# A change to a kernel

A Trainium2 kernel in raw Bass. Each change is traced through the code before it is run; then its result is given, and at the end why.

## The inputs

From the reference program:

~~~python
kernel_name = 'mk_sandwich_d1_jaxref_r8_24f7d8'
_drawn_inputs = setup_inputs
def setup_inputs(seed: int=0):
    np.random.seed(seed)
    _w = jnp.asarray
    def _L0_attn_setup():
        import jax, jax.numpy as jnp
        import numpy as np
        DILATION_RATE = 4
        SEGMENT_SIZE = 64
        key = jax.random.key(seed)
        x = jax.random.normal(key, (4, 1024, 128), dtype=jnp.float32)
        return {'x': x}
    _L0_attn_in = _L0_attn_setup()
    def _L0_ffn_setup():
        import math
        import jax, jax.numpy as jnp
        import numpy as np
        B, T, D, H, E, K, S = (4, 512, 128, 256, 16, 2, 2)
        ROUTE_SCALE = 1.0
        def _swiglu(x, w1, w3, w2):
            return jax.nn.silu(x @ w1) * (x @ w3) @ w2
        key = jax.random.key(seed)
        ks = jax.random.split(key, 9)
        s = 0.02
        return {'x': jax.random.normal(ks[0], (B, T, D), jnp.float32), 'gate_w': jax.random.normal(ks[1], (D, E), jnp.float32) * s, 'gate_b': jnp.zeros((E,), jnp.float32), 'ew1': jax.random.normal(ks[2], (E, D, H), jnp.float32) * s, 'ew3': jax.random.normal(ks[3], (E, D, H), jnp.float32) * s, 'ew2': jax.random.normal(ks[4], (E, H, D), jnp.float32) * s, 'sw1': jax.random.normal(ks[5], (S, D, H), jnp.float32) * s, 'sw3': jax.random.normal(ks[6], (S, D, H), jnp.float32) * s, 'sw2': jax.random.normal(ks[7], (S, H, D), jnp.float32) * s}
    _L0_ffn_in = _L0_ffn_setup()
    _d = {'L0_attn_x': _L0_attn_in['x'], 'L0_ffn_gate_w': _L0_ffn_in['gate_w'], 'L0_ffn_gate_b': _L0_ffn_in['gate_b'], 'L0_ffn_ew1': _L0_ffn_in['ew1'], 'L0_ffn_ew3': _L0_ffn_in['ew3'], 'L0_ffn_ew2': _L0_ffn_in['ew2'], 'L0_ffn_sw1': _L0_ffn_in['sw1'], 'L0_ffn_sw3': _L0_ffn_in['sw3'], 'L0_ffn_sw2': _L0_ffn_in['sw2']}
    _x0 = _d['L0_attn_x']
    _d['L0_attn_x'] = jax.random.normal(jax.random.fold_in(jax.random.key(seed), 1), (4, 512, 128), dtype=_x0.dtype)
    del _x0
    return _d
def setup_inputs(seed=0):
    import zlib
    import numpy as np
    out = dict(_drawn_inputs(seed))
    spreads = {'L0_ffn_gate_b': (0.0, 0.1)}
    factors = {}
    for name, (base, spread) in spreads.items():
        noise = np.random.default_rng([zlib.crc32(name.encode()), seed]).standard_normal(out[name].shape)
        drawn = base * np.exp(spread * noise) if base else spread * noise
        out[name] = jnp.asarray(drawn.astype(out[name].dtype))
    for name, factor in factors.items():
        out[name] = (out[name] * factor).astype(out[name].dtype)
    return out
~~~

## The kernel

This version passes the check below. Parts that the changes do not touch are left out, as marked.

~~~python
from contextlib import ExitStack
import concourse.bass as bass
import numpy as np
from concourse import mybir
B, T, D, E, H, S = 4, 512, 128, 16, 256, 2
N = B * T
NT = N // 128
CAP = 320
CH = 8
CW = N // CH
HB = H // 128
SLOT_ROWS = (128, 128, 64)
# ... lines 13 to 19 stand in the diff
SCALED = (1, 2)
UNROLLED = 8
BY_SCALAR = 2
# ... lines 23 to 38 stand in the diff
    p = np.arange(128)
    c[:, C_ID:C_ID + 128] = np.eye(128)
    same = p[:, None] // CH == p[None, :] // CH
    c[:, C_BLOCK:C_BLOCK + 128] = same
# ... lines 43 to 56 stand in the diff
    for k in range(3):
# ... lines 58 to 63 stand in the diff
    f32, bf16, f16, i32 = mybir.dt.float32, mybir.dt.bfloat16, mybir.dt.float16, mybir.dt.int32
    ALU, ACT, AX = mybir.AluOpType, mybir.ActivationFunctionType, mybir.AxisListType.X
    v, s_, g_ = nc.vector, nc.scalar, nc.gpsimd
    ctx = ExitStack()
    with ctx:
        def sb(name, shape, dt=f32):
            return ctx.enter_context(nc.sbuf_tensor(name, shape, dt))
        def sem(name):
            return ctx.enter_context(nc.semaphore(name))
        htab = nc.dram_tensor("htab", [N + 1, HW], f32).ap()
        ytab = nc.dram_tensor("ytab", [2 * N, D], f32).ap()
        def tiled(ap):
            v = ap.rearrange("(a q rp r2) d -> r2 rp q a d", q=64, rp=2, r2=2)
            return [[v[r2][rp] for rp in range(2)] for r2 in range(2)]
        def tiles(buf):
            v = buf[:, :, :].rearrange("p (a rp) d -> p rp a d", rp=2)
            return [[v[64 * r2:64 * r2 + 64, rp] for rp in range(2)] for r2 in range(2)]
# ... lines 81 to 88 stand in the diff
        ones = sb("ones", [128, 2])
        zeros = sb("zeros", [128, 512])
        idle = sb("idle", [128, 512], bf16)
        bn = [sb(f"bn{k}", [128, NT, 6]) for k in range(4)]
        mv = [sb(f"mv{k}", [128, NT, 2]) for k in range(4)]
        var = [sb(f"var{k}", [128, NT]) for k in range(4)]
# ... lines 95 to 100 left out
        lg = sb("lg", [128, NT, E])
        mx = sb("mx", [128, NT])
        ex = sb("ex", [128, NT, E])
        sc = sb("sc", [128, NT, E])
# ... lines 105 to 118 stand in the diff
        act = sb("act", [128, E])
        rank = sb("rank", [128, E])
        used = sb("used", [128, E])
        at_place = sb("at_place", [128, E])
        lval = sb("lval", [128, 1])
        lspread = sb("lspread", [128, E], bf16)
        elist = sb("elist", [128, E])
# ... lines 126 to 144 stand in the diff
        tied = sb("tied", [128, CW])
        rem = sb("rem", [128, 1])
        offs = sb("offs", [128, 2])
        off = sb("off", [128, 1])
        gstart = sb("gstart", [128, 1])
        R = sb("R", [128, CW + 1], f16)
        Dl = sb("Dl", [128, CW + 1], f16)
        w1s = sb("w1s", [128, S, H])
# ... lines 153 to 160 stand in the diff
        idx = sb("idx", [128, AHEAD, 3], i32)
        ne1 = sb("ne1", [128, AHEAD, 3])
        dst = sb("dst", [128, AHEAD, 3], i32)
# ... lines 164 to 167 left out
        w3e = sb("w3e", [128, AHEAD, H])
        w2e = sb("w2e", [128, AHEAD, HB, D])
        xgT = sb("xgT", [128, 2, CAP])
# ... lines 171 to 183 stand in the diff
            return slice(8 * (b % 2) + b // 2, 8 * (b % 2) + 8, 2) if last else slice(4 * b, 4 * b + 4)
        def group_tiles(b, last=False):
            return range(NT)[group(b, last)]
        def attended_pair(t):
            return bank[4 + (t // 2) % 4][:, 0:2 * (D + 2)].rearrange("p (t d) -> p t d", t=2)
# ... lines 189 to 192 left out
        def load_x(eng, r2):
            for half_ in range(2):
                a = CH // 2 * half_
                for rp in range(2):
                    eng.dma_start(tiles(xs_in)[r2][rp][:, a:a + CH // 2], tiled(x)[r2][rp][:, a:a + CH // 2]).then_inc(s_x[half_], 16)
        s_id, s_const, s_w, s_bias = sem("identity_loaded"), sem("constants_loaded"), sem("weights_loaded"), sem("bias_loaded")
        s_x = [sem("x_first_half_loaded"), sem("x_second_half_loaded")]
        s_zero, s_pad, s_hw = sem("zeros_set"), sem("pad_row_written"), sem("htab_written")
        s_half, s_set = sem("half_set"), sem("fills_set")
        s_var = [sem(f"var{k}_ready") for k in range(4)]
        s_r = [sem(f"rstd{k}_ready") for k in range(4)]
        s_sh1, s_idle, s_xnv = sem("attn_shift_ready"), sem("idle_set"), sem("xn_by_vector_ready")
        s_hv, s_scaled = sem("last_h_ready"), sem("attention_scaled")
        s_last = sem("last_tiles_ready")
        s_fin4 = sem("last_result_ready")
        s_xn, s_xt, s_xtc = sem("xn_ready"), sem("x_transposed"), sem("xT_copied")
        s_sc, s_ex, s_pv, s_x1 = sem("scores_ready"), sem("probs_ready"), sem("attn_ready"), sem("x1_ready")
        s_h, s_ht, s_htc, s_lg = sem("h_ready"), sem("h_transposed"), sem("hT_copied"), sem("logits_ready")
        s_lmx, s_gex = sem("logits_centred"), sem("gate_exp_ready")
        s_h1 = sem("choices_in_h")
# ... lines 213 to 219 stand in the diff
        s_ge, s_G, s_tok = sem("slots_compared"), sem("prefix_rows_ready"), sem("tokens_of_slots")
        s_wl = [sem(f"expert_weights{k}_loaded") for k in range(AHEAD)]
        s_gat = [sem(f"rows{k}_gathered") for k in range(AHEAD)]
        s_sct = [sem("rows_scattered_even"), sem("rows_scattered_odd")]
        s_idx, s_dst = sem("index_copied"), sem("destinations_ready")
        s_gt, s_gtc = sem("gathered_transposed"), sem("gathered_T_copied")
        s_eu, s_es, s_eg, s_ed, s_yc = (sem("expert_up_done"), sem("expert_silu_done"), sem("expert_gu_done"),
                                        sem("expert_down_done"), sem("expert_out_copied"))
        s_y1 = sem("expert_first_tile_copied")
        s_yl = [sem("y_of_even_tiles_loaded"), sem("y_of_odd_tiles_loaded")]
        s_y3 = sem("last_choices_added")
# ... lines 231 to 237 stand in the diff
                    body(i + k, k % AHEAD)
                    if k + 1 < UNROLLED:
                        from_(i, k + 1)
            with eng.Fori(start, E - UNROLLED + 1 + start, UNROLLED) as i:
# ... lines 242 to 247 left out
        def load_results(eng, r2):
            for rp in range(2):
                eng.dma_start(tiles(y)[r2][rp], tiled(ytab[:, :])[r2][rp]).then_inc(s_yl[rp], 16)
        def store(eng, g, r2):
            eng.wait_ge(s_fin, g + 1) if g < B - 1 else eng.wait_ge(s_fin4, 1)
            a = group(g, True).start // 2
            eng.dma_start(tiled(out)[r2][g // 2][:, a:a + 4], tiles(res)[r2][g // 2][:, a:a + 4]).then_inc(s_out, 16)
# ... lines 255 to 258 left out
        def _(sp):
# ... lines 260 to 271 left out
            for r2 in range(2):
                for rp in range(2):
                    sp.dma_start(tiled(htab[0:N, :])[r2][rp], tiles(h)[r2][rp]).then_inc(s_hw, 16)
            sp.wait_ge(s_list, 1)
            n = in_use(sp)
            def load_weights(j, k):
                e = sp.value_load(elist_i[0:1, bass.ds(j, 1)], min_val=0, max_val=E - 1)
                sp.wait_ge(s_ed, j + 1 - AHEAD + START)
                sp.dma_start(w1e[:, k], ew1[bass.ds(e, 1)].rearrange("o d h -> d (o h)")).then_inc(s_wl[k], 16)
                sp.dma_start(w3e[:, k], ew3[bass.ds(e, 1)].rearrange("o d h -> d (o h)")).then_inc(s_wl[k], 16)
                sp.dma_start(w2e[:, k], ew2[bass.ds(e, 1)].rearrange("o (k p) d -> p (o k) d", p=128)).then_inc(s_wl[k], 16)
# ... lines 283 to 288 left out
            sp.wait_ge(s_out, 128)
        @block.gpsimd
        def _(pool):
# ... lines 292 to 298 stand in the diff
                seen = (3 if k == 3 else 2) * b
                pool.wait_ge(s_var[k], b + 1)
                g_.tensor_tensor(rstd[k][:, q], var[k][:, q], half[:], ALU.pow).then_inc(s_r[k], 1)
                if shifted:
                    pool.wait_ge(s_r[k], seen + 1)
                    g_.tensor_tensor(shift[k][:, q], nmean[k][:, q], rstd[k][:, q], ALU.mult).then_inc(s_r[k], 1)
# ... lines 305 to 308 left out
                    normalise(1, b, False)
                if b:
                    normalise(2, b - 1, True)
# ... lines 312 to 318 stand in the diff
            pool.wait_ge(s_zero, 1)
            for k in range(8):
# ... lines 321 to 331 stand in the diff
            n = in_use(pool)
            last_token, last_result = pool.to_reg(N), pool.to_reg(2 * N - 1)
            def gather(j, k):
                pool.wait_ge(s_gt, j + 1 - AHEAD + START)
                pool.wait_ge(s_dst, j + 1 - AHEAD + START)
                pool.wait_ge(s_tok, j + 1 + START)
                g_.tensor_copy(idx[:, k], tokf[:, bass.ds(3 * j, 3)]).then_inc(s_idx, 1)
# ... lines 339 to 345 left out
            def scatter(j, k):
                this = pool.compute_val(j + 1 + START)
                pool.wait_ge(s_sct[0], ZEROED)
                pool.wait_ge(s_dst, this)
                pool.wait_ge(s_y1, this)
# ... lines 351 to 376 left out
        def _(ac):
# ... lines 378 to 401 left out
            def copy_hT(b):
                ac.wait_ge(s_ht, b + 1)
                s_.activation(hT[:, 512 * b:512 * b + 512], bank[b % 2][:, :], ACT.Identity).then_inc(s_htc, 1)
            norm_x(0), norm_x(1), copy_xT(0), copy_xT(1), exponentials(0), exponentials(1), copy_xT(2)
            copy_xT(3), exponentials(2), exponentials(3)
            def gate_exponentials(part_):
                ac.wait_ge(s_lmx, part_ + 1)
                q = slice(4 * GATE_PARTS[part_][0], 4 * GATE_PARTS[part_][1])
                s_.activation(ex[:, q, :], sc[:, q, :], ACT.Exp).then_inc(s_gex, 1)
            ac.wait_ge(s_w, 64)
            s_.activation(w2m[:], w2s[:], ACT.Identity, scale=1.0 / S).then_inc(s_w2m, 1)
            def scale_attended(b):
                ac.wait_ge(s_r[1], b + 1)
                for t in group_tiles(b):
                    ins = s_.activation(x1[:, t, :], attended(t)[:, 0:D], ACT.Identity, scale=rstd[1][:, t:t + 1])
                    if t % 2:
                        ins.then_inc(s_scaled, 1)
            scale_attended(1), norm_h(0), scale_attended(2), copy_hT(0), norm_h(1), copy_hT(1)
            norm_h(2), copy_hT(2), copy_hT(B - 1)
# ... lines 421 to 432 stand in the diff
                s_.activation(xgT[:, k % 2], bank[0][:, 0:CAP], ACT.Identity).then_inc(s_gtc, 1)
            def hidden(j, k):
                for hb in range(HB):
                    ac.wait_ge(s_eu, 2 * j + hb + 1)
                    s_.activation(sile[:, hb], bank[G_BANK[hb]][:, 0:CAP], ACT.Silu).then_inc(s_es, 1)
            def weigh(j, k):
                ac.wait_ge(s_ed, j + 1 + START)
                ac.wait_ge(s_sct[k % 2], 24 * (j - k % 2) + ZEROED)
                ac.wait_ge(s_dst, j + 1 + START)
                for m, rows in enumerate(SLOT_ROWS):
                    last = s_.activation(ye[0:rows, k % 2, m], bank[6][0:rows, 128 * m:128 * m + 128], ACT.Identity,
                                         scale=wslot[0:rows, k, m:m + 1])
                    if m == 0:
                        last.then_inc(s_y1, 1)
                last.then_inc(s_yc, 1)
# ... lines 448 to 468 left out
        def _(dv):
            done = [0]
            def link(ins):
                done[0] += 1
                ins.then_inc(s_v, 1)
                dv.wait_ge(s_v, done[0])
            def mark(ins):
                done[0] += 1
                ins.then_inc(s_v, 1)
                return done[0]
# ... lines 479 to 578 left out
            def biased(part_):
                q, logits, over_experts = part_of(part_)
                dv.wait_ge(s_v, wrote["divided", part_])
                wrote["biased", part_] = mark(v.tensor_tensor(sc[:, q, :], sc[:, q, :],
                                                              over_tiles(bias[:], len(range(NT)[q])), ALU.add))
            def best(part_):
                dv.wait_ge(s_v, wrote["biased", part_])
# ... lines 586 to 588 left out
            def picked(part_, tiles_):
                dv.wait_ge(s_v, wrote["best", part_])
# ... lines 591 to 594 left out
            largest(1), biased(0), centred(1), best(0)
            summed(1), picked(0, range(0, 4)), inverted(1), picked(0, range(4, 8)), divided(1)
            picked(0, range(8, 12)), biased(1), best(1)
# ... lines 598 to 685 stand in the diff
            link(v.tensor_tensor_scan(tied[:], one, ties[:], 0.0, ALU.mult, ALU.add))
            dv.wait_ge(s_eqt, 1)
            v.tensor_scalar(rem[:], bank[6][:, 0:1], -1.0, float(CAP), ALU.mult, ALU.add)
            link(v.tensor_copy(offs[:], bank[6][:, 2:4]))
            v.tensor_scalar(off[:], offs[:, 1:2], rem[:, 0:1], offs[:, 0:1], ALU.min, ALU.add)
            link(v.tensor_scalar(tied[:], tied[:], offs[:, 1:2], rem[:, 0:1], ALU.add, ALU.min))
            v.scalar_tensor_tensor(R[:, 0:CW], aboves[:], offs[:, 0:1], tied[:], ALU.add, ALU.add).then_inc(s_R, 1)
            link(v.tensor_tensor(gstart[:], off[:], cst[:, C_GBASE:C_GBASE + 1], ALU.add))
            dv.wait_ge(s_list, 1)
            def compare(j, k):
                dv.wait_ge(s_G, j - 1 + START)
                v.tensor_scalar(ge[:, k], cst[:, C_IOTA:C_IOTA + 384], of_slot(e320, j), gstart[:, 0:1],
                                ALU.add, ALU.is_ge).then_inc(s_ge, 1)
            def tokens(j, k):
                dv.wait_ge(s_G, j + 1 + START)
                dv.wait_ge(s_tok, j + START)
                for m in range(3):
                    prefix = bank[P_BANK[k][m]]
                    last = v.tensor_scalar(junk[:, m], prefix[:, 0:CW], cst[:, C_SLOT + m:C_SLOT + m + 1],
                                           prefix[:, CW:CW + 1], ALU.is_le, ALU.add,
                                           accum_out=tokf[:, bass.ds(3 * j + m, 1)])
# ... lines 707 to 718 left out
            steps = done[0]
            def expert(j, k):
                dv.wait_ge(s_gat[k], loaded(j, k))
                v.tensor_scalar(ne1[:, k], xg[:, k, :, D], of_slot(elist, j), None, ALU.not_equal)
                v.tensor_tensor(wdiff[:, k], xg[:, k, :, D + 2], xg[:, k, :, D + 1], ALU.subtract).then_inc(s_v, 3)
                dv.wait_ge(s_v, steps + 6 * j + 3)
                v.tensor_tensor(wdiff[:, k], wdiff[:, k], ne1[:, k], ALU.mult).then_inc(s_v, 3)
                dv.wait_ge(s_v, steps + 6 * j + 6)
                dv.wait_ge(s_yc, j + 1 - AHEAD + START)
                v.tensor_tensor(wslot[:, k], wdiff[:, k], xg[:, k, :, D + 1], ALU.add)
                dv.wait_ge(s_sct[k % 2], 24 * (j - k % 2) + 48 - 24 * AHEAD + ZEROED)
                dv.wait_ge(s_tok, n + START)
                v.scalar_tensor_tensor(dst[:, k], ne1[:, k], float(N), tokf[:, bass.ds(3 * j, 3)],
                                       ALU.mult, ALU.add).then_inc(s_dst, 1)
                for hb in range(HB):
# ... lines 734 to 739 stand in the diff
            def residual(b):
                q = group(b, True)
                dv.wait_ge(s_n4, b + 1)
                v.tensor_tensor(res[:, q, :], total[:, q, :], x1[:, q, :], ALU.add).then_inc(s_fin, 1)
# ... lines 744 to 746 left out
            v.tensor_tensor(y[:, q, :], y[:, q, :], y[:, NT + q.start:NT + q.stop:2, :], ALU.add).then_inc(s_y3, 1)
            end_stats(2), end_stats(3), residual(0), residual(1)
            dv.wait_ge(s_r[3], 3 * B - 2)
            for i, t in enumerate(group_tiles(B - 1, True)):
                v.scalar_tensor_tensor(total[:, t, :], bank[SUM_BANK[B - 1]][:, 128 * i:128 * i + 128],
                                       rstd[3][:, t:t + 1], x1[:, t, :], ALU.mult, ALU.add).then_inc(s_last, 1)
            residual(2)
        @block.tensor
        def _(pe):
            t_ = nc.tensor
            def keep_clock(bank_, times):
                for _i in range(times):
                    t_.matmul(bank[bank_][:], idle[:, 0:128], idle[:], start=True, stop=True)
# ... lines 760 to 768 left out
            def scores(b):
# ... lines 770 to 772 left out
                for t in range(4):
                    xt = xnT[:, 4 * b + t, :]
# ... lines 775 to 789 left out
            def gate(b):
                pe.wait_ge(s_htc, b + 1)
                part_ = b // 3
                for t in range(4 * b, 4 * b + 4):
                    at = E * (t - 4 * GATE_PARTS[part_][0])
# ... lines 795 to 806 left out
            keep_clock(3, 4)
            pe.wait_ge(s_w, 64)
            for b in range(B):
                transpose_h(b)
                keep_clock(3, 4 if b < 2 else 2)
# ... lines 812 to 872 stand in the diff
                pe.wait_ge(s_ge, j + 1)
                pe.wait_ge(s_tok, j - 1 + START)
                for m in range(3):
                    last = t_.matmul(bank[P_BANK[k % 2][m]][:, 0:CW + 1], ge[:, k % 2, 128 * m:128 * m + 128], Dl[:],
                                     start=True, stop=True)
                last.then_inc(s_G, 1)
            def prefixes_and_clock(j, k):
# ... lines 880 to 887 stand in the diff
                pe.wait_ge(s_gtc, j + START)
                for m, rows in enumerate(SLOT_ROWS):
                    last = t_.transpose(bank[0][:, 128 * m:128 * m + rows], xg[0:rows, k, m, 0:D],
                                        ident[0:rows, 0:rows])
                last.then_inc(s_gt, 1)
            def expert_up(j, k):
                pe.wait_ge(s_wl[k], loaded(j, k))
                pe.wait_ge(s_gtc, j + 1 + START)
                pe.wait_ge(s_eg, 2 * j + START)
# ... lines 897 to 900 left out
            def expert_down(j, k):
                pe.wait_ge(s_yc, j + START)
                for hb in range(HB):
                    pe.wait_ge(s_eg, 2 * j + hb + 1 + START)
# ... lines 905 to 908 left out
                last.then_inc(s_ed, 1)
            pe.wait_ge(s_tok, n + START)
            transpose_gathered(0, 0)
            def expert(j, k):
                expert_up(j, k)
                with pe.If(j + 1 < n):
# ... lines 915 to 926 stand in the diff
                    pe.wait_ge(s_yl[g // 2], 32)
                else:
                    pe.wait_ge(s_y3, 1)
# ... lines 930 to 955 left out
~~~

## The check

Each version is built for the chip and then run in the instruction-level simulator with its race detector on. The run must end, and the outputs must be finite and agree with the reference within bounds. A version can fail by a data race, a semaphore race, a deadlock, NaN or inf, wrong values, a read of memory that it has not written, or a refusal by the build. The simulator fills memory that was never written with NaN and refuses most reads of bytes that still belong to an earlier tile.

## Change 1, to the kernel above

~~~diff
--- before.py
+++ after.py
@@ -13,7 +13,11 @@
 HW = 132
 EPS = 1e-5
 UNASSIGNED = -1.0e38
-ROUNDS = 8
+BITS = (5, 5, 6, 5, 5, 6)
+SHIFT = tuple(32 - sum(BITS[:k + 1]) for k in range(len(BITS)))
+PAIRS = 2 * NT
+HALF_UPS = 32
+BEFORE_SEARCH = 13
 SU = S * HB
 ZEROED = 64
 AHEAD = 4
@@ -23,16 +27,14 @@
 START = 4
 C_ID, C_BLOCK, C_BEFORE, C_DELTA = 0, 128, 256, 384
 C_IOTA = 512
-C_CAND = C_IOTA + 384
-C_STEP = C_CAND + 3 * (2 * ROUNDS)
-C_FIRST = C_STEP + 2 * ROUNDS
-C_EIX = C_FIRST + 3
+C_EIX = C_IOTA + 384
 C_PLACE = C_EIX + E
 C_SPREAD = C_PLACE + 1
 C_SLOT = C_SPREAD + E
 C_GBASE = C_SLOT + 3
 C_CBASE = C_GBASE + 1
-C_PAD = C_CBASE + 1
+C_ROWS = C_CBASE + 1
+C_PAD = C_ROWS + 128
 C_ALL = C_PAD + HW
 def constants():
     c = np.zeros((128, C_ALL), np.float32)
@@ -43,14 +45,6 @@
     c[:, C_BEFORE:C_BEFORE + 128] = same & (p[:, None] < p[None, :])
     c[:, C_DELTA:C_DELTA + 128] = np.eye(128) - np.eye(128, k=1)
     c[:, C_IOTA:C_IOTA + 384] = np.arange(384)
-    for k in range(2 * ROUNDS):
-        c[:, C_STEP + k] = 4 ** (ROUNDS - 1 - k % ROUNDS) * (65536 if k < ROUNDS else 1)
-    for half_ in range(2):
-        for k in range(ROUNDS):
-            r = half_ * ROUNDS + k
-            following = c[0, C_STEP + r + 1] * np.arange(1, 4) if k < ROUNDS - 1 else np.zeros(3)
-            c[:, C_CAND + 3 * r:C_CAND + 3 * r + 3] = following - c[0, C_STEP + r]
-    c[:, C_FIRST:C_FIRST + 3] = 4 ** (ROUNDS - 1) * np.arange(1, 4)
     c[:, C_EIX:C_EIX + E] = np.arange(E)
     c[:, C_PLACE] = p // CH + 1
     c[:, C_SPREAD:C_SPREAD + E] = p[:, None] == CH * np.arange(E)
@@ -58,6 +52,7 @@
         c[:, C_SLOT + k] = p + 128 * k
     c[:, C_GBASE] = CAP * (p // CH)
     c[:, C_CBASE] = CW * (p % CH)
+    c[:E, C_ROWS:C_ROWS + 128] = p[None, :] // CH == np.arange(E)[:, None]
     c[:, C_PAD + D] = -1.0
     return c
 def build(nc, x, gate_w, gate_b, ew1, ew3, ew2, sw1, sw3, sw2, consts, out):
@@ -81,8 +76,8 @@
         cst = sb("cst", [128, C_ALL])
         xs_in = sb("x_in", [128, NT, D])
         xn = sb("xn", [128, NT, D + 2])
-        xnT = sb("xnT", [128, NT, 128])
-        P = sb("P", [128, NT, 128])
+        y = sb("y", [128, 2 * NT, D])
+        xnT, P = y[:, 0:NT, :], y[:, NT:2 * NT, :]
         x1 = sb("x1", [128, NT, D])
         h = sb("h", [128, NT, HW])
         hT = sb("hT", [128, NT * 128])
@@ -105,14 +100,35 @@
         inv = sb("inv", [128, NT])
         top = sb("top", [128, NT, 8])
         pick = sb("pick", [128, NT, 8], mybir.dt.uint32)
-        oh1 = sb("oh1", [128, NT, E])
-        oh2 = sb("oh2", [128, NT, E])
+        ohp = sb("ohp", [128, PAIRS, E], bf16)
+        prod = sb("prod", [128, PAIRS, E])
+        kv = sb("kv", [128, PAIRS])
+        key = sb("key", [128, PAIRS])
+        flip = sb("flip", [128, PAIRS], i32)
+        code = sb("code", [128, PAIRS], i32)
+        digit_i = sb("digit_i", [128, len(BITS), PAIRS], i32)
+        digit = sb("digit", [128, len(BITS), PAIRS, 2], bf16)
+        levels = sb("levels", [128, 64], bf16)
+        reached = sb("reached", [128, 2, PAIRS * 64], bf16)
+        masked = sb("masked", [128, PAIRS, E], bf16)
+        same = sb("same", [128, PAIRS, E], bf16)
+        found = sb("found", [E, len(BITS)], bf16)
+        junk_d = sb("junk_d", [E, 2, 64])
+        past = sb("past", [E, 1])
+        room = sb("room", [E, 1])
+        id16 = sb("id16", [E, E], bf16)
+        rows_of = sb("rows_of", [E, 3, 128], bf16)
+        upper_i = sb("upper_i", [128, 1], i32)
+        upper = sb("upper", [128, 1], i32)
+        sign_i = sb("sign_i", [128, 1], i32)
+        unflip = sb("unflip", [128, 1], i32)
+        lower_i = sb("lower_i", [128, 1], i32)
+        limit = sb("limit", [128, 1], i32)
         asg = sb("asg", [128, NT, E], bf16)
         bias = sb("bias", [128, E])
         gw = sb("gw", [128, E])
         wmP = sb("wmP", [128, 2, E, CH])
         onesb = sb("onesb", [128, 128], bf16)
-        blockb = sb("blockb", [128, 128], bf16)
         beforef = cst[:, C_BEFORE:C_BEFORE + 128]
         deltah = sb("deltah", [128, 128], f16)
         ident = cst[:, C_ID:C_ID + 128]
@@ -126,19 +142,8 @@
         e320 = sb("e320", [128, E + AHEAD])
         elist_i = sb("elist_i", [128, E + 1], i32)
         K = sb("K", [128, CW])
-        m32 = sb("m32", [128, CW], i32)
-        s32 = sb("s32", [128, CW], i32)
-        part = sb("part", [128, 2, CW], i32)
-        hi = sb("hi", [128, CW])
-        lo = sb("lo", [128, CW])
-        key2 = sb("key2", [128, CW])
-        assigned = sb("assigned", [128, CW])
         junk = sb("junk", [128, 3, CW])
         above = sb("above", [128, CW])
-        cand = sb("cand", [128, 3])
-        cnt = sb("cnt", [128, 3], bf16)
-        step = sb("step", [128, 1])
-        moves = sb("moves", [128, 3, 4])
         tot = sb("tot", [128, 2])
         ties = sb("ties", [128, CW])
         aboves = sb("aboves", [128, CW])
@@ -153,8 +158,7 @@
         w3s = sb("w3s", [128, S, H])
         w2s = sb("w2s", [128, S * HB, D])
         w2m = sb("w2m", [128, S * HB, D])
-        sil = sb("sil", [128, 2, 512])
-        upc = sb("upc", [128, 2, 512])
+        upc = sb("upc", [128, 4 * SU, 512])
         gu = sb("gu", [128, 4 * SU, 512])
         ge = sb("ge", [128, 2, 384], f16)
         tokf = sb("tokf", [128, 3 * (E + AHEAD + 1)])
@@ -171,13 +175,12 @@
         sile = sb("sile", [128, HB, CAP])
         gue = sb("gue", [128, HB, CAP])
         ye = sb("ye", [128, 2, 3, D])
-        y = sb("y", [128, 2 * NT, D])
         total = sb("total", [128, NT, D])
         res = xs_in
         bank = [ctx.enter_context(nc.psum_tensor(f"bank{i}", [128, 512], f32)) for i in range(8)]
         P_BANK = ((0, 1, 2), (3, 5, 6))
         G_BANK, U_BANK = (1, 2), (3, 5)
-        SG_BANK, SU_BANK = (0, 1), (3, 5)
+        UP_BANK = [(0, 1, 3, 5)[u % 4] if u < BEFORE_SEARCH + len(BITS) - 1 else (4, 7)[u % 2] for u in range(HALF_UPS)]
         GATE_PARTS, GATE_BANK = ((0, 3), (3, 4)), (2, 4)
         SUM_BANK = (4, 0, 7, 1)
         def group(b, last=False):
@@ -213,7 +216,9 @@
         s_nct = sem("expert_counts_ready")
         s_lval, s_spread, s_list = sem("list_values_ready"), sem("list_spread"), sem("list_ready")
         s_wm, s_kt = sem("masked_logits_ready"), sem("expert_major_ready")
-        s_cnt, s_tot = sem("counts_ready"), sem("totals_ready")
+        s_reach, s_cnt, s_found = sem("levels_reached"), sem("counts_ready"), sem("digit_found")
+        s_bc, s_same, s_thr = sem("digit_broadcast"), sem("matches_ready"), sem("threshold_rows_ready")
+        s_tables = sem("small_tables_ready")
         s_up, s_sil, s_gu, s_w2m = sem("shared_up_done"), sem("shared_silu_done"), sem("shared_gu_done"), sem("mean_w2_ready")
         s_eq, s_eqt, s_R, s_D, s_Dc = (sem("ties_counted"), sem("tie_totals"), sem("rows_ready"), sem("differences_ready"),
                                        sem("differences_copied"))
@@ -231,7 +236,7 @@
         s_sum = sem("result_summed")
         s_n4, s_fin, s_out = sem("result_normed"), sem("result_ready"), sem("out_written")
         s_v, s_dv = sem("vector_step"), sem("vector_end_step")
-        counts_from_start = (s_sil, s_gu, s_gt, s_dst, s_yc, s_y1, s_gtc, s_eg, s_ed, s_tok, s_G)
+        counts_from_start = (s_gt, s_dst, s_yc, s_y1, s_gtc, s_eg, s_ed, s_tok, s_G)
         def places(eng, n, body, start=0):
             def from_(i, k):
                 with eng.If(i + k < n):
@@ -292,7 +297,7 @@
             pool.memset(half[:], -0.5).then_inc(s_half, 1)
             pool.memset(zeros[:], 0.0).then_inc(s_zero, 1)
             g_.memset(xn[:, :, D:D + 2], 1.0)
-            g_.memset(P[:], 0.0).then_inc(s_set, 1)
+            g_.memset(P, 0.0).then_inc(s_set, 1)
             pool.wait_ge(s_half, 1)
             def normalise(k, b, shifted):
                 q = group(b, k == 3)
@@ -312,7 +317,11 @@
             pool.wait_ge(s_r[1], B)
             g_.tensor_tensor(shift[1][:], mv[1][:, :, 0], rstd[1][:], ALU.mult).then_inc(s_sh1, 1)
             pool.wait_ge(s_const, 16)
-            g_.tensor_copy(blockb[:], cst[:, C_BLOCK:C_BLOCK + 128])
+            g_.tensor_copy(levels[:], cst[:, C_IOTA + 2:C_IOTA + 66])
+            for m in range(3):
+                g_.tensor_scalar(rows_of[:, m], cst[0:E, C_ROWS:C_ROWS + 128], float(1 << SHIFT[m] - 16), None, ALU.mult)
+            pool.wait_ge(s_id, 16)
+            g_.tensor_copy(id16[:], ident[0:E, 0:E]).then_inc(s_tables, 1)
             g_.tensor_copy(deltah[:], cst[:, C_DELTA:C_DELTA + 128])
             g_.memset(onesb[:], 1.0)
             g_.memset(ones[:], 1.0).then_inc(s_set, 1)
@@ -321,11 +330,6 @@
                 pool.dma_start(ytab[N // 4 * k:N // 4 * (k + 1), :].rearrange("(p r) d -> p (r d)", p=128),
                                zeros[:, :]).then_inc(s_sct[k % 2], 16)
             g_.memset(xg[:], 0.0)
-            with pool.Fori(0, 4) as c:
-                for k in range(SU):
-                    pool.wait_ge(s_sil, c * SU + k + 1 + START)
-                    g_.tensor_tensor(gu[:, bass.ds(c * SU + k, 1), :].rearrange("p o n -> p (o n)"), sil[:, k % 2], upc[:, k % 2],
-                                     ALU.mult).then_inc(s_gu, 1)
             pool.wait_ge(s_sct[1], ZEROED)
             pool.wait_ge(s_pad, 16)
             pool.wait_ge(s_list, 1)
@@ -421,12 +425,13 @@
             gate_exponentials(0)
             gate_exponentials(1)
             s_.preload_act_table(ACT.Silu)
-            with ac.Fori(0, 4) as c:
-                for k in range(SU):
-                    ac.wait_ge(s_up, c * SU + k + 1)
-                    ac.wait_ge(s_gu, c * SU + k - 1 + START)
-                    s_.activation(sil[:, k % 2], bank[SG_BANK[k % 2]][:], ACT.Silu)
-                    s_.activation(upc[:, k % 2], bank[SU_BANK[k % 2]][:], ACT.Identity).then_inc(s_sil, 1)
+            def activate_up(u):
+                at, half_ = u // 2, slice(256 * (u % 2), 256 * (u % 2) + 256)
+                ac.wait_ge(s_up, u + 1)
+                s_.activation(gu[:, at, half_], bank[UP_BANK[u]][:, 0:256], ACT.Silu)
+                s_.activation(upc[:, at, half_], bank[UP_BANK[u]][:, 256:512], ACT.Identity).then_inc(s_sil, 1)
+            for u in range(HALF_UPS):
+                activate_up(u)
             n = in_use(ac)
             def copy_gathered(j, k):
                 ac.wait_ge(s_gt, j + 1 + START)
@@ -598,88 +603,108 @@
             link(picked(1, range(12, 16)))
             dv.wait_ge(s_const, 16)
             eix = over_tiles(cst[:, C_EIX:C_EIX + E], NT)
-            v.tensor_tensor(oh1[:], eix, pick[:, :, 0:1].broadcast_to([128, NT, E]), ALU.is_equal)
-            link(v.tensor_tensor(oh2[:], eix, pick[:, :, 1:2].broadcast_to([128, NT, E]), ALU.is_equal))
-            link(v.scalar_tensor_tensor(asg[:], oh1[:], -0.5, oh2[:], ALU.add, ALU.add))
+            for c in range(2):
+                last = v.tensor_tensor(ohp[:, NT * c:NT * c + NT, :], eix, pick[:, :, c:c + 1].broadcast_to([128, NT, E]),
+                                       ALU.is_equal)
+            link(last)
+            for c in range(2):
+                last = v.tensor_tensor(prod[:, NT * c:NT * c + NT, :], ohp[:, NT * c:NT * c + NT, :], lg[:], ALU.mult)
+            link(last)
+            link(v.tensor_reduce(kv[:], prod[:], AX, ALU.add))
+            link(v.tensor_scalar(key[:], kv[:], 0.0, None, ALU.add))
+            link(v.tensor_scalar(flip[:], key[:, :].bitcast(i32), 31, -2147483648, ALU.arith_shift_right, ALU.bitwise_or))
+            link(v.tensor_tensor(code[:], key[:, :].bitcast(i32), flip[:], ALU.bitwise_xor))
+            def extract(ks):
+                for k in ks:
+                    last = v.tensor_scalar(digit_i[:, k], code[:], SHIFT[k], (1 << BITS[k]) - 1, ALU.logical_shift_right,
+                                           ALU.bitwise_and)
+                link(last)
+                q = slice(ks[0], ks[-1] + 1)
+                twice = digit_i[:, q, :].rearrange("p k (n o) -> p (k n) o", o=1).broadcast_to([128, PAIRS * len(ks), 2])
+                link(v.tensor_scalar(digit[:, q].rearrange("p k n o -> p (k n) o"), twice, 1.0, None, ALU.add))
+            def reach(k):
+                n_levels = 1 << BITS[k]
+                of_pair = digit[:, k].rearrange("p n (j o) -> p n j o", j=1).broadcast_to([128, PAIRS, n_levels // 2, 2])
+                level = levels[:, 0:n_levels].rearrange("p (n j o) -> p n j o", n=1, o=2).broadcast_to(
+                    [128, PAIRS, n_levels // 2, 2])
+                v.tensor_tensor(reached[:, k % 2, 0:PAIRS * n_levels].rearrange("p (n j o) -> p n j o", n=PAIRS, o=2),
+                                of_pair, level, ALU.is_ge).then_inc(s_reach, 1)
+            def mask(k):
+                of_pair = digit[:, k].rearrange("p n (j o) -> p n j o", j=1).broadcast_to([128, PAIRS, E // 2, 2])
+                before = ohp if k == 0 else same
+                link(v.tensor_tensor(masked[:, :, :].rearrange("p n (j o) -> p n j o", o=2),
+                                     before[:, :, :].rearrange("p n (j o) -> p n j o", o=2), of_pair, ALU.mult))
+            def counts(k):
+                return bank[6][0:E, 0:1 << BITS[k]]
+            def find(k):
+                dv.wait_ge(s_cnt, k + 1)
+                v.tensor_scalar(junk_d[:, 0, 0:1 << BITS[k]], counts(k), room[:, 0:1] if k else float(CAP), None,
+                                ALU.is_ge, ALU.add, accum_out=found[:, k:k + 1]).then_inc(s_found, 1)
+            def leave(k):
+                dv.wait_ge(s_found, k + 1)
+                link(v.scalar_tensor_tensor(junk_d[:, 1, 0:1 << BITS[k]], cst[0:E, C_IOTA:C_IOTA + (1 << BITS[k])],
+                                            found[:, k:k + 1], counts(k), ALU.is_equal, ALU.mult, accum_out=past[:, 0:1]))
+                if k:
+                    link(v.tensor_tensor(room[:], room[:], past[:], ALU.subtract))
+                else:
+                    link(v.tensor_scalar(room[:], past[:], -1.0, float(CAP), ALU.mult, ALU.add))
+            def match(k):
+                dv.wait_ge(s_bc, k + 1)
+                of_expert = bank[7][:, 0:E].rearrange("p (n e) -> p n e", n=1).broadcast_to([128, NT, E])
+                for c in range(2):
+                    q = slice(NT * c, NT * c + NT)
+                    v.scalar_tensor_tensor(same[:, q, :], masked[:, q, :], -1.0, of_expert, ALU.add,
+                                           ALU.is_equal).then_inc(s_same, 1)
+                dv.wait_ge(s_same, 2 * k + 2)
+            extract((0,))
+            dv.wait_ge(s_tables, 1)
+            reach(0)
+            mask(0)
+            extract((1, 2, 3, 4, 5))
+            reach(1)
+            find(0), leave(0), match(0), mask(1)
+            for m in range(2):
+                v.tensor_copy(h[:, :, D + 1 + m], kv[:, NT * m:NT * m + NT])
+            v.memset(h[:, :, D + 3], 0.0)
+            v.tensor_copy(h[:, :, D], pick[:, :, 0]).then_inc(s_h1, 1)
+            link(v.scalar_tensor_tensor(asg[:], ohp[:, 0:NT, :], -0.5, ohp[:, NT:PAIRS, :], ALU.add, ALU.add))
             for rp in range(2):
                 last = v.scalar_tensor_tensor(wmP[:, rp, :, :].rearrange("p e c -> p c e"), asg[:, rp::2, :], -2 * UNASSIGNED,
                                               lg[:, rp::2, :], ALU.mult, ALU.min)
             last.then_inc(s_wm, 1)
-            v.tensor_tensor(oh1[:], oh1[:], lg[:], ALU.mult)
-            weighed = mark(v.tensor_tensor(oh2[:], oh2[:], lg[:], ALU.mult))
+            find(1), leave(1), match(1), mask(2), reach(2)
             dv.wait_ge(s_kt, 1)
             by_token = "p (q rp r2) -> p rp r2 q"
-            kt = bank[7][:, 0:CW]
-            key_in = mark(v.tensor_scalar(K[:, :].rearrange(by_token, rp=2, r2=2),
-                                          kt.rearrange("p (rp r2 q) -> p rp r2 q", rp=2, r2=2), 0.0, None, ALU.add))
-            dv.wait_ge(s_v, weighed)
-            v.tensor_reduce(h[:, :, D + 1], oh1[:], AX, ALU.add)
-            dv.wait_ge(s_v, key_in)
-            sign = mark(v.tensor_scalar(m32[:], K[:, :].bitcast(i32), 31, 2147483647, ALU.arith_shift_right, ALU.bitwise_and))
-            v.tensor_reduce(h[:, :, D + 2], oh2[:], AX, ALU.add)
-            dv.wait_ge(s_v, sign)
-            ordered = mark(v.tensor_tensor(s32[:], K[:, :].bitcast(i32), m32[:], ALU.bitwise_xor))
-            v.memset(h[:, :, D + 3], 0.0)
-            v.tensor_copy(h[:, :, D], pick[:, :, 0]).then_inc(s_h1, 1)
-            v.tensor_scalar(cand[:], cst[:, C_FIRST:C_FIRST + 3], 65536.0, -2147483648.0, ALU.mult, ALU.add)
-            dv.wait_ge(s_v, ordered)
-            upper = mark(v.tensor_scalar(part[:, 0], s32[:], -65536, None, ALU.bitwise_and))
-            v.tensor_scalar(part[:, 1], s32[:], 65535, None, ALU.bitwise_and)
-            dv.wait_ge(s_v, upper)
-            link(v.tensor_copy(hi[:], part[:, 0]))
-            start = done[0]
-            per_round, between = 3, 6
-            def search(half_, key, i, k):
-                nth = half_ * ROUNDS + i * 4 + k
-                steps = start + nth * per_round + half_ * between
-                for m in range(3):
-                    last = v.tensor_scalar(junk[:, m], key[:], cand[:, m:m + 1], None, ALU.is_ge, ALU.add,
-                                           accum_out=cnt[:, m:m + 1])
-                last.then_inc(s_cnt, 1)
-                v.tensor_scalar(moves[:, :, 3], cst[:, bass.ds(C_CAND + 3 * nth, 3)], cand[:, 0:1], None,
-                                ALU.add)
-                v.tensor_copy(step[:], cst[:, bass.ds(C_STEP + nth, 1)]).then_inc(s_v, 1)
-                dv.wait_ge(s_v, steps + 1)
-                dv.wait_ge(s_tot, nth + 1)
-                v.tensor_scalar(moves[:, :, 0:3], bank[6][:, 0:3].rearrange("p (o m) -> p o m", o=1).broadcast_to([128, 3, 3]),
-                                float(CAP), step[:, 0:1], ALU.is_ge, ALU.mult).then_inc(s_v, 1)
-                dv.wait_ge(s_v, steps + 2)
-                v.tensor_reduce(cand[:], moves[:], AX, ALU.add).then_inc(s_v, 1)
-                dv.wait_ge(s_v, steps + 3)
-            with dv.Fori(0, 2) as i:
-                for k in range(4):
-                    search(0, hi, i, k)
-            done[0] += ROUNDS * per_round
+            v.tensor_scalar(K[:, :].rearrange(by_token, rp=2, r2=2),
+                            bank[2][:, 0:CW].rearrange("p (rp r2 q) -> p rp r2 q", rp=2, r2=2), 0.0, None, ALU.add)
+            find(2), leave(2), match(2), mask(3), reach(3)
             dv.wait_ge(s_nct, 1)
-            link(v.tensor_scalar(act[:], bank[6][:, 256:256 + E], 0.5 - N / 2, None, ALU.is_gt))
+            link(v.tensor_scalar(act[:], bank[2][:, 256:256 + E], 0.5 - N / 2, None, ALU.is_gt))
             v.tensor_tensor(used[:], act[:], cst[:, C_EIX:C_EIX + E], ALU.mult)
-            ranked = mark(v.tensor_tensor_scan(rank[:], ones[:, 0:1].broadcast_to([128, E]), act[:], 0.0, ALU.mult, ALU.add))
-            lower = mark(v.tensor_copy(lo[:], part[:, 1]))
-            dv.wait_ge(s_v, ranked)
-            placed = mark(v.scalar_tensor_tensor(at_place[:], rank[:], cst[:, C_PLACE:C_PLACE + 1], used[:], ALU.is_equal,
-                                                 ALU.mult, accum_out=lval[:, 0:1]))
-            dv.wait_ge(s_v, lower)
-            based = mark(v.scalar_tensor_tensor(key2[:], hi[:], cand[:, 0:1], lo[:], ALU.subtract, ALU.add))
-            dv.wait_ge(s_v, placed)
+            link(v.tensor_tensor_scan(rank[:], ones[:, 0:1].broadcast_to([128, E]), act[:], 0.0, ALU.mult, ALU.add))
+            link(v.scalar_tensor_tensor(at_place[:], rank[:], cst[:, C_PLACE:C_PLACE + 1], used[:], ALU.is_equal,
+                                        ALU.mult, accum_out=lval[:, 0:1]))
             v.tensor_scalar(lspread[:], cst[:, C_SPREAD:C_SPREAD + E], lval[:, 0:1], None, ALU.mult).then_inc(s_lval, 1)
-            dv.wait_ge(s_v, based)
-            first = mark(v.tensor_copy(cand[:], cst[:, C_FIRST:C_FIRST + 3]))
-            v.tensor_scalar(assigned[:], K[:], UNASSIGNED / 2, None, ALU.is_gt)
+            find(3), leave(3), match(3), mask(4), reach(4)
+            dv.wait_ge(s_thr, 1)
+            link(v.tensor_scalar(upper_i[:], bank[2][:, 300:301], 512.0, None, ALU.max))
+            link(v.tensor_scalar(upper[:], upper_i[:], 16, None, ALU.logical_shift_left))
+            link(v.tensor_scalar(sign_i[:], upper[:], -1, 31, ALU.bitwise_xor, ALU.arith_shift_right))
+            link(v.tensor_scalar(unflip[:], sign_i[:], -2147483648, None, ALU.bitwise_or))
             v.tensor_copy(R[:, CW:CW + 1], cst[:, C_CBASE:C_CBASE + 1])
             v.tensor_copy(elist_i[:, E:E + 1], rank[:, E - 1:E])
+            find(4), leave(4), match(4), mask(5), reach(5)
             dv.wait_ge(s_spread, 1)
-            v.tensor_scalar(e320[:, 0:E], bank[6][:, 272:272 + E], float(CAP), None, ALU.mult)
-            v.tensor_copy(elist[:], bank[6][:, 272:272 + E])
-            v.tensor_copy(elist_i[:, 0:E], bank[6][:, 272:272 + E]).then_inc(s_list, 1)
-            dv.wait_ge(s_v, first)
-            assert done[0] == start + ROUNDS * per_round + between
-            with dv.Fori(0, 2) as i:
-                for k in range(4):
-                    search(1, key2, i, k)
-            done[0] += ROUNDS * per_round
-            v.tensor_scalar(above[:], key2[:], cand[:, 0:1], None, ALU.is_gt, ALU.add, accum_out=tot[:, 0:1])
-            v.scalar_tensor_tensor(ties[:], key2[:], cand[:, 0:1], assigned[:], ALU.is_equal, ALU.mult,
-                                   accum_out=tot[:, 1:2]).then_inc(s_eq, 1)
+            v.tensor_scalar(e320[:, 0:E], bank[2][:, 272:272 + E], float(CAP), None, ALU.mult)
+            v.tensor_copy(elist[:], bank[2][:, 272:272 + E])
+            v.tensor_copy(elist_i[:, 0:E], bank[2][:, 272:272 + E]).then_inc(s_list, 1)
+            find(5)
+            dv.wait_ge(s_thr, 2)
+            link(v.tensor_copy(lower_i[:], bank[2][:, 301:302]))
+            link(v.tensor_scalar(limit[:], lower_i[:], upper[:, 0:1], unflip[:, 0:1], ALU.bitwise_or, ALU.bitwise_xor))
+            least = limit[:, 0:1].bitcast(f32)
+            v.tensor_scalar(above[:], K[:], least, None, ALU.is_gt, ALU.add, accum_out=tot[:, 0:1])
+            v.tensor_scalar(ties[:], K[:], least, None, ALU.is_equal, ALU.add, accum_out=tot[:, 1:2]).then_inc(s_eq, 1)
             dv.wait_ge(s_eq, 1)
             one = ones[:, 0:1].broadcast_to([128, CW])
             v.tensor_tensor_scan(aboves[:], one, above[:], 0.0, ALU.mult, ALU.add)
@@ -734,6 +759,9 @@
                     dv.wait_ge(s_es, 2 * j + hb + 1)
                     v.tensor_tensor(gue[:, hb], sile[:, hb], bank[U_BANK[hb]][:, 0:CAP], ALU.mult).then_inc(s_eg, 1)
             places(dv, n, expert)
+            dv.wait_ge(s_sil, HALF_UPS)
+            for at in range(4 * SU):
+                v.tensor_tensor(gu[:, at, :], gu[:, at, :], upc[:, at, :], ALU.mult).then_inc(s_gu, 1)
             def end_stats(b):
                 dv.wait_ge(s_sum, b + 1)
                 stats(3, b, lambda i, t: bank[SUM_BANK[b]][:, 128 * i:128 * i + 128])
@@ -812,61 +840,76 @@
                 gate(b)
                 if b < 2:
                     keep_clock(3, 6 - 3 * b)
-            def up(c, k):
-                sh, hb = k // HB, k % HB
-                xt = hT[:, bass.ds(c * 512, 512)]
-                pe.wait_ge(s_sil, c * SU + k - 1 + START)
-                t_.matmul(bank[SG_BANK[k % 2]][:], w1s[:, sh, 128 * hb:128 * hb + 128], xt, start=True, stop=True)
-                t_.matmul(bank[SU_BANK[k % 2]][:], w3s[:, sh, 128 * hb:128 * hb + 128], xt,
-                          start=True, stop=True).then_inc(s_up, 1)
-            def totals(nth):
-                pe.wait_ge(s_cnt, nth + 1)
-                t_.matmul(bank[6][:, 0:3], blockb[:], cnt[:], start=True, stop=True).then_inc(s_tot, 1)
+            def up_gate(u):
+                c, k, at = u // (2 * SU), u // 2 % SU, 512 * (u // (2 * SU)) + 256 * (u % 2)
+                used_by = [w for w in range(u) if UP_BANK[w] == UP_BANK[u]]
+                if used_by:
+                    pe.wait_ge(s_sil, used_by[-1] + 1)
+                t_.matmul(bank[UP_BANK[u]][:, 0:256], w1s[:, k // HB, 128 * (k % HB):128 * (k % HB) + 128],
+                          hT[:, at:at + 256], start=True, stop=True)
+            def up_linear(u):
+                k, at = u // 2 % SU, 512 * (u // (2 * SU)) + 256 * (u % 2)
+                t_.matmul(bank[UP_BANK[u]][:, 256:512], w3s[:, k // HB, 128 * (k % HB):128 * (k % HB) + 128],
+                          hT[:, at:at + 256], start=True, stop=True).then_inc(s_up, 1)
+            def ups(first, end):
+                for u in range(first, end):
+                    up_gate(u), up_linear(u)
+            def count(k):
+                n_levels = 1 << BITS[k]
+                pe.wait_ge(s_reach, k + 1)
+                for c in range(2):
+                    if k:
+                        pe.wait_ge(s_same, 2 * k - 1 + c)
+                    for p in range(NT * c, NT * c + NT):
+                        last = t_.matmul(bank[6][0:E, 0:n_levels], (same if k else ohp)[:, p, :],
+                                         reached[:, k % 2, n_levels * p:n_levels * p + n_levels],
+                                         start=p == 0, stop=p == PAIRS - 1)
+                last.then_inc(s_cnt, 1)
+            def broadcast(k):
+                pe.wait_ge(s_found, k + 1)
+                t_.matmul(bank[7][:, 0:E], found[:, k:k + 1].broadcast_to([E, 128]), id16[:], start=True,
+                          stop=True).then_inc(s_bc, 1)
+            def threshold(half_):
+                pe.wait_ge(s_found, 3 * half_ + 3)
+                for m in range(3):
+                    last = t_.matmul(bank[2][:, 300 + half_:301 + half_], rows_of[:, m],
+                                     found[:, 3 * half_ + m:3 * half_ + m + 1], start=m == 0, stop=m == 2)
+                last.then_inc(s_thr, 1)
             def down(g, i):
                 t = group_tiles(g, True)[i]
                 for k in range(SU):
                     t_.matmul(bank[SUM_BANK[g]][:, 128 * i:128 * i + 128],
                               gu[:, SU * (t // 4) + k, 128 * (t % 4):128 * (t % 4) + 128],
                               w2m[:, k, :], start=i == 0 and k == 0, stop=False)
-            up(0, 0), up(0, 1), up(0, 2)
-            keep_clock(6, 4)
+            ups(0, BEFORE_SEARCH)
+            pe.wait_ge(s_tables, 1)
+            count(0), up_gate(BEFORE_SEARCH), broadcast(0), up_linear(BEFORE_SEARCH)
+            count(1), up_gate(BEFORE_SEARCH + 1), broadcast(1), up_linear(BEFORE_SEARCH + 1)
             pe.wait_ge(s_wm, 1)
             for rp in range(2):
-                last = t_.transpose(bank[7][:, 128 * rp:128 * rp + 128],
+                last = t_.transpose(bank[2][:, 128 * rp:128 * rp + 128],
                                     wmP[:, rp, :, :].rearrange("p e c -> p (e c)"), ident)
             last.then_inc(s_kt, 1)
+            count(2), up_gate(BEFORE_SEARCH + 2), broadcast(2), up_linear(BEFORE_SEARCH + 2)
             pe.wait_ge(s_set, 2)
             for t in range(NT):
-                last = t_.matmul(bank[6][:, 256:256 + E], onesb[:], asg[:, t, :], start=t == 0, stop=t == NT - 1)
+                last = t_.matmul(bank[2][:, 256:256 + E], onesb[:], asg[:, t, :], start=t == 0, stop=t == NT - 1)
             last.then_inc(s_nct, 1)
-            up(0, 3)
-            keep_clock(2, 7)
-            def rounds(i):
-                for k in range(SU):
-                    totals(4 * i + k)
-                    up(i + 1, k)
-            with pe.Fori(0, 2) as i:
-                rounds(i)
-            keep_clock(2, 2)
+            count(3), up_gate(BEFORE_SEARCH + 3), broadcast(3), threshold(0), up_linear(BEFORE_SEARCH + 3)
+            count(4), up_gate(BEFORE_SEARCH + 4), broadcast(4), up_linear(BEFORE_SEARCH + 4)
             pe.wait_ge(s_lval, 1)
-            t_.matmul(bank[6][:, 272:272 + E], onesb[:], lspread[:], start=True, stop=True).then_inc(s_spread, 1)
-            keep_clock(2, 5)
-            rounds(2)
-            for t in range(4):
-                totals(12 + t)
-                if t == 0:
-                    pe.wait_ge(s_gu, 2 * SU + START)
-                    pe.wait_ge(s_w2m, 1)
-                    pe.wait_ge(s_sil, 4 * SU + START)
-                down(0, t)
-                keep_clock(0, 2)
+            t_.matmul(bank[2][:, 272:272 + E], onesb[:], lspread[:], start=True, stop=True).then_inc(s_spread, 1)
+            count(5), threshold(1)
+            done_ups = BEFORE_SEARCH + len(BITS) - 1
+            ups(done_ups, done_ups + 1)
             pe.wait_ge(s_eq, 1)
             t_.matmul(bank[6][:, 0:2], cst[:, C_BLOCK:C_BLOCK + 128], tot[:], start=True, stop=True)
             t_.matmul(bank[6][:, 2:4], beforef, tot[:], start=True, stop=True).then_inc(s_eqt, 1)
-            down(2, 0), down(2, 1)
+            ups(done_ups + 1, done_ups + 3)
             n = in_use(pe)
             pe.wait_ge(s_R, 1)
             t_.matmul(bank[5][:, 0:CW + 1], deltah[:], R[:], start=True, stop=True).then_inc(s_D, 1)
+            pe.wait_ge(s_sil, done_ups)
             keep_clock(0, 2)
             pe.wait_ge(s_Dc, 1)
             def prefixes(j, k):
@@ -880,8 +923,8 @@
                 prefixes(j, k)
                 pe.wait_ge(s_tok, j + START)
                 keep_clock(P_BANK[(k + 1) % 2][0], 4)
-            prefixes(0, 0), down(2, 2)
-            prefixes(1, 1), down(2, 3)
+            prefixes(0, 0), prefixes(1, 1)
+            ups(done_ups + 3, HALF_UPS)
             places(pe, n, prefixes_and_clock, 2)
             def transpose_gathered(j, k):
                 pe.wait_ge(s_gat[k], loaded(j, k))
@@ -915,12 +958,13 @@
                     transpose_gathered(j + 1, (k + 1) % AHEAD)
                 expert_down(j, k)
             places(pe, n, expert)
-            pe.wait_ge(s_gu, 4 * SU + START)
             pe.wait_ge(s_eg, 2 * n + START)
-            for g in (1, 3):
-                for i in range(4):
-                    down(g, i)
-            keep_clock(2, 12)
+            pe.wait_ge(s_w2m, 1)
+            for c in range(4):
+                pe.wait_ge(s_gu, SU * (c + 1))
+                for g in (0, 2) if c < 2 else (1, 3):
+                    down(g, 2 * (c % 2)), down(g, 2 * (c % 2) + 1)
+            keep_clock(2, 2)
             for g in range(B):
                 choices = 2 if g < B - 1 else 1
                 if g < B - 1:
~~~

### Trace

1. Hunks in order.
- Constants: `BITS`, `SHIFT`, `PAIRS`, `HALF_UPS`, `BEFORE_SEARCH`; the candidate and step columns leave `cst`, and `C_ROWS` (128 columns) enters.
- SBUF: `xnT` and `P` become views of `y`. `ohp`, `prod`, `reached`, `masked`, `same`, `digit*`, `found`, `rows_of`, `id16` and others are added. `oh1`, `oh2`, `blockb`, `m32`, `s32`, `part`, `hi`, `lo`, `key2`, `assigned`, `cand` and `sil` go. `upc` grows from `[128, 2, 512]` to `[128, 4 * SU, 512]`.
- PSUM: `UP_BANK` over banks 0, 1, 3, 5, then 4, 7. Counts sit in bank 6, the broadcast in 7, and keys, counts and thresholds in 2.
- Semaphores: `s_reach`, `s_found`, `s_bc`, `s_same`, `s_thr`, `s_tables`; `s_sil` and `s_gu` leave `counts_from_start`.
- Pool: the product loop goes, small tables come. Scalar: 32 unrolled `activate_up`. Vector: radix search, products after the experts. Tensor: half-ups interleaved with `count` and `broadcast`, all `down` calls at the end.

2. Is the digit arithmetic right? `SHIFT` is 27, 22, 16, 11, 6, 0. `levels` holds l+2 and `digit` holds d+1, so column l counts d >= l+1. `find` counts the columns that still have `room`, giving the digit. `leave` picks the column equal to the digit, the count strictly above. `match` tests `masked - 1 == found`; a masked-out entry gives -1, never a digit. The largest value, 65, is exact in bf16.

3. What of an expert with fewer than 320 pairs? All its digits are 0. The max with 512 gives upper code 0x0200, and un-flipping yields 0xFDFFxxxx, about -4e37. That lies above -1e38, so every assigned key is above the limit and the unassigned ones are not. `rows_of` weights are 2048, 64, 1, which fit both halves. The last OR and XOR use i32 pointer scalars, which the Trainium skill's DVE scalar operands page says reach the lane as raw bits.

4. Are the search buffers safe? `reach(2)` rewrites `reached[:, 0]` after `find(1)`, hence after `count(0)`. `count(1)` waits `s_reach` 2 and `s_same` 1, then 2; `count(5)` waits 6, then 9 and 10. `match(k)` rewrites `same` only after `s_bc` k+1, which follows `s_found`, which follows `s_cnt`. `broadcast(k+1)` waits for `find(k+1)`, issued after `dv.wait_ge(s_same, 2 * k + 2)`, so bank 7 is already read.

5. Can bank 2 be read by Vector while Tensor writes it? `K` is read before `find(2)`, and the expert counts follow `broadcast(2)`, which waits `s_found` 3. `act` is read before `find(3)`; `threshold(0)` follows `broadcast(3)`. `upper_i` is read before `find(4)`; the list spread follows `broadcast(4)`. The three list reads precede `find(5)`, for which `threshold(1)` waits. Ordered in all four places.

6. The half-ups. u=0..17 use banks 0, 1, 3, 5; u=18 uses 4, u=19 uses 7, u=31 uses 7. u=4 waits `s_sil` 1; u=20 waits `s_sil` 19. The `deltah` matmul into bank 5 comes after u=20, so the read of u=15 has ended. Prefixes wait `s_sil` 18, which covers banks 0, 1, 3, 5. u=21..31 come after two prefixes and need only Scalar, which needs only `s_up`: no cycle.

7. Final sums. For c=0 groups 0 and 2 take tiles 0, 2 and 1, 3, all at `t // 4 == 0`, with `s_gu` 4. For c=3 groups 1 and 3 take 12, 14 and 13, 15 with `s_gu` 16. The four groups use banks 4, 0, 7, 1, each with one opening start. Bits are not cleared across groups.

8. Does SBUF still fit? The growth: `upc` +28672, `reached` +8192, `prod` 2048, `ohp`, `masked`, `same` 1024 each, less `xnT` and `P` 16384, `sil` 4096 and the old search buffers. Net is about +14.7 kB, so the total is worth forming in bytes per partition.
- `cst` has 1194 columns: 4776. `x_in` 8192, `xn` 8320, `y` 16384, `x1` 8192, `h` 8448, `hT` 8192: running 62504.
- `ones` 8, `zeros` 2048, `idle` 1024, `bn` 1536, `mv` 512, `var` 256: 67888. `lg`, `mx`, `ex`, `sc` 3136, `inv` 64, `top` and `pick` 1024: 72112.
- `ohp` 1024, `prod` 2048, four pair vectors 512, `digit_i` 768, `digit` 768, `levels` 128, `reached` 8192, `masked` and `same` 2048, `found` to `rows_of` 1332, six scalars 24: 88956.
- `asg` 512, `bias` and `gw` 128, `wmP` 1024, `onesb` and `deltah` 512, `act` to `elist` 356, `e320` and `elist_i` 148: 91636.
- `K` 1024, `junk` 3072, `above` 1024, `tot` 8, `ties`, `aboves`, `tied` 3072, small 20, `R` and `Dl` 1028: 100884.
- Shared weights 8192, `upc` 32768, `gu` 32768, `ge` 1536, `tokf` 252, `idx`, `ne1`, `dst` 144: 176544.
- `w3e`, `w2e` 8192, `xgT` 2560, `sile` and `gue` 5120, `ye` 3072, `total` 8192: 203680.

9. Declarations not printed (lines 95 to 100 and 164 to 167) must hold `w1e`, `xg`, `wdiff`, `wslot`, `rstd`, `shift`, `nmean`, `half`. By their uses `w1e[:, k]` takes 256 floats for AHEAD slots: 4096. `xg[:, k, m, 0:D]` with fields up to D+2, gathered from rows of `HW` = 132, gives 4*3*132*4 = 6336. `wdiff` and `wslot` take 96. The sum is 214208 before `rstd` and its companions, which add some hundreds.

10. The Trainium skill's SBUF page gives 224 KiB less 16 KiB for the DMA descriptor scratch, about 208 KiB = 212992 bytes. 214208 is over by 1216 even without the companions. This kernel issues DMAs from Pool, whose descriptor rings live in that carveout. Before the change the same sum was near 199500, which fits. Tensors of 16 partitions such as `rows_of` reserve their bytes on all partitions, so they count in full. The sum's weak points are the unprinted declarations, taken from their uses, and the exact figure the allocator enforces.

11. Weighing. The search, bank order and semaphore counts closed where traced, so no race or wrong value was found. The riskiest new access otherwise is bank 2, closed by `pe.wait_ge(s_found, k + 1)` in `broadcast` and by the `s_found` wait in `threshold`. The remaining finding is space: about 1 to 2 kB beyond the usable partition, met at allocation before anything runs. The forecast is a refusal by the build, with real doubt left for the exact limit.

Verdict before the run: the build refuses it (chance of passing: 39 in 100).

### Result

The version was refused by the build.

~~~text
AssertionError: ran out of SBUF while allocating tensor total (dt.float32[128, 16, 128]); need 8192B, have 5248B (base=224096, top=229344)
  line 997, in kernel: build(nc, *args)
  line 178, in build: total = sb("total", [128, NT, D])
  line 65, in sb: return ctx.enter_context(nc.sbuf_tensor(name, shape, dt))
~~~

## Trying a fix

Steps 8 to 10 found this fault. `total` needs 8192 bytes and 5248 are left, so the partition is short by 2944. The enlarged `upc` of 32768 bytes set it off. A repair can reuse dead bytes; `upc` is last read by the products that precede every sum.

~~~diff
--- before.py
+++ after.py
@@ -176,5 +176,5 @@
         gue = sb("gue", [128, HB, CAP])
         ye = sb("ye", [128, 2, 3, D])
-        total = sb("total", [128, NT, D])
+        total = upc[:, 0:4, :].rearrange("p a (t d) -> p (a t) d", d=D)
         res = xs_in
         bank = [ctx.enter_context(nc.psum_tensor(f"bank{i}", [128, 512], f32)) for i in range(8)]
~~~

No allocation is needed for `total`: four rows of 512 floats give its 16 by 128 floats. The final sums wait for `s_gu` 16, so all reads of `upc` end before results derived from those sums can be written there. The risk is an unprinted use of `total` that is earlier or needs a tensor rather than a view, or a second fault that the refused allocation hid. The ordering traced closed, so passing is likelier. Chance of passing: 76 in 100.

The patched version passed the check.

The build accepts the patched version and the check passes; it was not run on a chip. The patch cures the fault for the check and gives up no part of the change. The last `down` calls of groups 0 and 2 wait only for `s_gu` 8, but every `s_sum` increment follows the wait for 16. The first `down` calls wait for only 4 of the 16 products. Lines that use `total` or `hT` are left out; by the printed lines `hT`, also 8192 bytes, could likely serve.

## Why change 1 failed

The SBUF tensors together must end at or below `top`, a rule that comes from the message.

The change grows the printed footprint by 14714 B per partition:
- `upc` adds 28672 B.
- The search buffers from `ohp` to `limit` add 16844 B, of which `reached` is 8192 B.
- `cst` gains a net 61 columns (+244 B).
- Against that, folding `xnT` and `P` into `y` frees 16384 B, and `sil`, `oh1`, `oh2`, `blockb` and the old search tensors free 14662 B.

`total` is the last `sb` call printed. The shortfall is less than its own size, so the refusal lands on it although its line is unchanged. Before the change the smaller sum protected that line.

On a chip the case does not arise: the build refuses the version, so no program exists.

On a chip. The build refuses this version, so no program exists and nothing reaches a chip.

The trace in hindsight. Steps 8 to 10 decided it. Recounted, 203680, 214208, +14.7 kB and 199500 all hold.

Step 11's "about 1 to 2 kB beyond the usable partition" is false: the shortfall is 2944 B.

Step 9 rested on left-out declarations. The trace's sum without `total` is 206016, and `base` is 224096, a gap of 18080. If the 16384 B scratch is counted in `base`, which is likely but not printed, 1696 B remain for the unprinted tensors and any padding, more than the "some hundreds" of step 9.

The result settles the doubt of step 10 about the enforced limit only as far as `top=229344`. The ordering arguments of steps 2 to 7 were not run in the failing version. The patched version, which shares those lines, passed.

To carry over. When a change adds or enlarges SBUF tensors, total all of them in bytes per partition, with the descriptor scratch that the SBUF page deducts, and credit every buffer that is merged or dropped. Expect the refusal to name the first allocation that no longer fits, here the last one printed, which need not be the one that grew.
